# A change to a kernel

A Trainium2 kernel in raw Bass. Each change is traced through the code before it is run; then its result is given, and at the end why.

## The kernel

This version passes the check below. Parts that the changes do not touch are left out, as marked.

~~~python
from contextlib import ExitStack
from dataclasses import dataclass
import numpy as np
import concourse.bass as bass
from concourse import mybir
F32, BF16, F16, F8, I32 = (mybir.dt.float32, mybir.dt.bfloat16, mybir.dt.float16,
                           mybir.dt.float8e4, mybir.dt.int32)
ALU = mybir.AluOpType
ACT = mybir.ActivationFunctionType
AX = mybir.AxisListType
LAYERS = 12
CLEAR_BEFORE = (2, 5, 8)
# ... lines 13 to 41 left out
    def sem(self, name):
        sem = self.nc.alloc_semaphore(f"{self.name}_{name}")
        Scope.sems.append(sem)
        return sem
# ... lines 46 to 58 left out
def bcast_last(ap, n):
    return ap.unsqueeze(2).broadcast_to([ap.shape[0], ap.shape[1], n])
# ... lines 61 to 146 left out
class GroupNorm:
# ... lines 148 to 176 left out
    def pe_transpose(self, nc, pe, cm, nT, g):
# ... lines 178 to 180 left out
        for n, b in enumerate(range(part.start, part.stop)):
# ... lines 182 to 189 left out
def residual_norm(nc, cm, name, y, nT_ps):
    PART = B // 2
    with Scope(nc, name) as sc:
# ... lines 193 to 197 left out
        with nc.Block() as block:
            @block.vector
            def _(dve):
                for n, half in enumerate(halves):
# ... lines 202 to 208 left out
                for n, half in enumerate(halves):
# ... lines 210 to 214 left out
            def _(pool):
                for n, half in enumerate(halves):
# ... lines 217 to 224 left out
            def _(act):
                for n, half in enumerate(halves):
# ... lines 227 to 236 left out
def attention(nc, cm, layers, project=True, src="x", distances=None, then=None, busy=False):
# ... lines 238 to 248 left out
    with Scope(nc, "_".join(l.name for l in layers)) as sc:
# ... lines 250 to 284 left out
        (zero_set, consts_set, skip_set, qk_mm, qk_set, turn_set, v_mm, v_set, scores_mm, max_set, diff_set, prob_set,
         turn_mm, turn_copied, weigh_mm, sums_set, sums_mm, recip_set, o_set, oT_mm, oT_set, y_mm) = (
            sc.sem(n) for n in ("zero_set", "consts_set", "skip_set", "qk_mm", "qk_set", "turn_set", "v_mm", "v_set",
                                "scores_mm", "max_set", "diff_set", "prob_set", "turn_mm", "turn_copied", "weigh_mm",
                                "sums_set", "sums_mm", "recip_set", "o_set", "oT_mm", "oT_set", "y_mm"))
# ... lines 290 to 302 left out
        with nc.Block() as block:
            @block.gpsimd
            def _(pool):
# ... lines 306 to 320 left out
                def spread_keys(b):
# ... lines 322 to 328 left out
                    pool.tensor_tensor(km[b % 2][:], bcast_mid(k_flat[:], HH), bcast_last(cm.col("head4"), S),
# ... lines 330 to 572 left out
            def _(dve):
# ... lines 574 to 576 left out
                def copy_qk(b):
# ... lines 578 to 581 left out
                    if spec(b).rope:
# ... lines 583 to 591 left out
                        if b < FIRST:
# ... lines 593 to 596 left out
                            nc.vector.tensor_tensor(km[b % 2][:], bcast_mid(k_flat[:], HH),
                                                    bcast_last(cm.col("head4"), S), ALU.mult).then_inc(qk_set, 1)
# ... lines 599 to 605 left out
                    elif spec(b).bias:
                        nc.vector.tensor_scalar(q[b % 2][:], qk_ps[:, 0, :], w(b, "bq"), None, ALU.add)
                        nc.vector.scalar_tensor_tensor(
                            out=km[b % 2][:], in0=bcast_mid(qk_ps[:, 1, :], HH), scalar=w(b, "bk"),
                            in1=bcast_last(cm.col("head4"), S), op0=ALU.add, op1=ALU.mult).then_inc(qk_set, 1)
                    else:
                        nc.vector.tensor_copy(q[b % 2][:], qk_ps[:, 0, :])
                        nc.vector.tensor_tensor(km[b % 2][:], bcast_mid(qk_ps[:, 1, :], HH),
                                                bcast_last(cm.col("head4"), S), ALU.mult).then_inc(qk_set, 1)
                def prefix_constants():
                    nc.vector.tensor_tensor(kpre[:], bcast_mid(wp("pk"), H), bcast_last(cm.col("head16"), PRE),
# ... lines 617 to 620 left out
                    for half in range(2):
                        dve.wait_ge(vown_set, half + 1)
                        nc.vector.tensor_tensor(vpre[:, half, :, :], bcast_mid(vown[:, half, :], HALF),
                                                bcast_last(cm.col("pre_head")[0:HALF * PRE, :], 32),
# ... lines 625 to 632 left out
                def maximum(b, half):
                    s, m = scores[:, half, :, :], mx[:, half, :]
                    prefix = spec(b).prefix
                    done = first_max[b] + (2 if prefix else 1) * half
                    dve.wait_ge(scores_mm, 2 * b + half + 1)
                    nc.vector.tensor_reduce(m, s, AX.X, ALU.max).then_inc(max_set, 1)
                    dve.wait_ge(max_set, done + 1)
                    if prefix:
# ... lines 641 to 643 left out
                        dve.wait_ge(max_set, done + 2)
                    if b >= 2:
                        dve.wait_ge(turn_mm, turn(b - 2, half, 1) + 1)
                    nc.vector.tensor_tensor(prob[b % 2][:, half, :, :], s, bcast_last(m, S),
                                            ALU.subtract).then_inc(diff_set, 1)
                def prefix_difference(b):
                    if spec(b).prefix:
                        if b >= 2 and spec(b - 2).prefix:
                            dve.wait_ge(turn_mm, pre_turn(b - 2) + 1)
                        nc.vector.tensor_tensor(ppre[b % 2][:].rearrange("p a h m -> p (a h) m"), pre[b % 2][:],
                                                bcast_last(mx[:].rearrange("p a h -> p (a h)"), PRE),
                                                ALU.subtract).then_inc(pre_diff, 1)
                def divide(b):
                    dve.wait_ge(sums_mm, b + 1)
                    nc.vector.reciprocal(rz[:], sums_q[:, :, DH]).then_inc(recip_set, 1)
                    dve.wait_ge(recip_set, b + 1)
                    if project:
                        after(dve, oT_mm, b)
                    nc.vector.tensor_tensor(o[:].rearrange("p (h e) -> p h e", e=DH), sums_q[:, :, 0:DH],
                                            bcast_last(rz[:], DH), ALU.mult).then_inc(o_set, 1)
# ... lines 664 to 672 left out
                for now in range(-1, T + 2):
# ... lines 674 to 693 left out
                    if inside(now - 1):
                        divide(now - 1)
# ... lines 696 to 744 left out
class DistanceAttention:
    def __init__(self, nc, cm, sc, name, mask, distances):
# ... lines 747 to 768 left out
        (self.zero_set, self.ones_set, self.restart_set, self.pad_set, self.qk_mm, self.qk_set,
         self.v_mm, self.v_set, self.scores_mm, self.max_set, self.diff_set, self.first_set, self.left_set, self.rate_set, self.product_set, self.root_set, self.effect_set,
         self.scaled_set, self.last_max, self.shift_set, self.prob_set, self.turn_mm, self.turn_copied, self.weigh_mm, self.sums_set, self.sums_mm, self.recip_set, self.o_set,
         self.oT_mm, self.oT_set, self.y_mm) = (
            sc.sem(n) for n in ("zero_set", "ones_set", "restart_set", "pad_set", "qk_mm", "qk_set", "v_mm", "v_set", "scores_mm", "max_set",
                                "diff_set", "first_set", "left_set", "rate_set", "product_set", "root_set",
                                "effect_set", "scaled_set", "last_max", "shift_set", "prob_set", "turn_mm",
                                "turn_copied", "weigh_mm", "sums_set", "sums_mm", "recip_set", "o_set", "oT_mm",
# ... lines 777 to 1055 left out
    def vector(self, dve):
# ... lines 1057 to 1088 left out
        recip_set = self.recip_set
# ... lines 1090 to 1105 left out
        def copy_qk(b):
# ... lines 1107 to 1109 left out
            nc.vector.scalar_tensor_tensor(
                out=km[b % 2][:], in0=bcast_mid(qk_ps[:, 1, :], HH), scalar=w("bk"),
                in1=bcast_last(cm.col("head4"), S), op0=ALU.add, op1=ALU.mult).then_inc(qk_set, 1)
# ... lines 1113 to 1118 left out
        def differences(b, half):
# ... lines 1120 to 1126 left out
            nc.vector.tensor_tensor(first[:, half, :, 0:S], s, bcast_last(m, S),
# ... lines 1128 to 1167 left out
        def divide(b):
            dve.wait_ge(sums_mm, b + 1)
            nc.vector.reciprocal(rz[:], sums_q[:, :, DH]).then_inc(recip_set, 1)
            dve.wait_ge(recip_set, 2 * b + 1)
            nc.vector.tensor_scalar(rz[:], rz[:], cm.col("not_first"), None, ALU.mult).then_inc(recip_set, 1)
            dve.wait_ge(recip_set, 2 * b + 2)
            after(dve, oT_mm, b)
            nc.vector.tensor_tensor(o[:].rearrange("p (h e) -> p h e", e=DH), sums_q[:, :, 0:DH],
                                    bcast_last(rz[:], DH), ALU.mult).then_inc(o_set, 1)
# ... lines 1177 to 1182 left out
        def rest():
            for now in range(B + 2):
# ... lines 1185 to 1198 left out
                if inside(now - 1):
                    divide(now - 1)
        return copy_qk, constants, differences, remaining, rest
HID0 = 4
def quantized_ffn(nc, cm):
# ... lines 1204 to 1207 left out
    with Scope(nc, name) as sc:
# ... lines 1209 to 1219 left out
        with nc.Block() as block:
# ... lines 1221 to 1270 left out
            def _(pe):
# ... lines 1272 to 1280 left out
                for u, (half, c) in enumerate(UNITS):
# ... lines 1282 to 1295 left out
def expert_ffn(nc, cm, out, out_stored):
# ... lines 1297 to 1299 left out
    with Scope(nc, name) as sc:
# ... lines 1301 to 1312 left out
        names = ("logit_mm", "v", "exp_set", "shareT_mm", "h_mm", "relu_set", "h_set", "spread_mm", "weighted",
                 "y_mm")
        (logit_mm, v, exp_set, shareT_mm, h_mm, relu_set, h_set, spread_mm, weighted, y_mm) = (sc.sem(n) for n in names)
# ... lines 1316 to 1318 left out
        with nc.Block() as block:
# ... lines 1320 to 1367 left out
            def _(act):
                act.wait_ge(v, LESS_READY)
                nc.scalar.activation(ex[:], ex[:], ACT.Exp).then_inc(exp_set, 1)
                for u, (half, c) in enumerate(UNITS):
# ... lines 1372 to 1377 left out
            def _(dve):
                done = [0]
                def step(ins):
                    done[0] += 1
                    ins.then_inc(v, 1)
                    dve.wait_ge(v, done[0])
                cm.need(dve, "const")
                step(nc.vector.tensor_copy(sel[:], bcast_last(cm.ident[0:EXPERTS, 0:EXPERTS], EF)))
# ... lines 1386 to 1389 left out
                done[0] += B
                dve.wait_ge(v, done[0])
                step(nc.vector.tensor_tensor(ex[:, :, 0:EXPERTS], logit[:], bcast_last(top[:, :, 0], EXPERTS),
                                             ALU.subtract))
                step(nc.vector.tensor_tensor(ex[:, :, EXPERTS], top[:, :, 1], top[:, :, 0], ALU.subtract))
                assert done[0] == LESS_READY
                step(nc.vector.tensor_tensor(high[:], logit[:], bcast_last(top[:, :, 1], EXPERTS), ALU.is_ge))
                dve.wait_ge(exp_set, 1)
                step(nc.vector.tensor_scalar(den[:], ex[:, :, EXPERTS], 1.0, None, ALU.add))
                step(nc.vector.reciprocal(den[:], den[:]))
                step(nc.vector.tensor_tensor(whole[:], ex[:, :, 0:EXPERTS], bcast_last(den[:], EXPERTS), ALU.mult))
                step(nc.vector.tensor_scalar(whole[:], whole[:], 1.0, None, ALU.is_ge))
                step(nc.vector.tensor_tensor(whole[:], whole[:], high[:], ALU.mult))
                assert done[0] == SHARES_READY
                dve.wait_ge(shareT_mm, 1)
                step(nc.vector.tensor_copy(shareT[:], nT_ps[0:EXPERTS, :, :].rearrange("p b t -> p (b t)")))
                for u, (half, c) in enumerate(UNITS):
# ... lines 1407 to 1436 left out
def gated_ffn(nc, cm):
    name = "l2f"
    HALF = N // 2
    with Scope(nc, name) as sc:
# ... lines 1441 to 1464 left out
        with nc.Block() as block:
            @block.vector
            def _(dve):
                done = [0]
                def step(ins):
                    done[0] += 1
                    ins.then_inc(v, 1)
                def settle():
                    dve.wait_ge(v, done[0])
# ... lines 1474 to 1635 left out
DI, CH, ST = 256, 2, 16
TAPS = 4
def state_space(nc, cm):
    name = "l2a"
    with Scope(nc, name) as sc:
# ... lines 1641 to 1667 left out
        dt_mm, low_set, exp_set, ln_set, dt_set, bc_mm, bc_set, part, parts_set = (
            sc.sem(n) for n in ("dt_mm", "low_set", "exp_set", "ln_set", "dt_set", "bc_mm", "bc_set", "part", "parts_set"))
# ... lines 1670 to 1677 left out
        by_pool = [s < ST - 1 and half == 1 for s, c, half in units]
        own = [by_pool[:n].count(by_pool[n]) for n in range(len(units))]
# ... lines 1680 to 1690 left out
        with nc.Block() as block:
            @block.gpsimd
            def _(pool):
# ... lines 1694 to 1702 left out
                for n, (s, c, half) in enumerate(units):
                    if by_pool[n]:
# ... lines 1705 to 1719 left out
            def _(pe):
                cm.need(pe, name)
                def convolve(c, h):
                    out = bank(c, h).rearrange("p (b t) -> p b t", t=S)
                    for n, k in enumerate((1, 0, 2, 3)):
# ... lines 1725 to 1762 left out
                for i, (c, h) in enumerate(by_chunk):
# ... lines 1764 to 1808 left out
                for i, (c, h) in enumerate(by_chunk):
                    pe.wait_ge(uT_set, i + 1)
                    nc.tensor.matmul(acc_ps[c][:, halves[h]], skip[:, c, :], part_of(xc, c, h), start=True, stop=False)
                for n in range(len(units) + 1):
                    if n + 2 < len(units):
                        inputs(n + 2)
                    if n:
# ... lines 1816 to 1821 left out
                        if not by_pool[n - 1]:
# ... lines 1823 to 1832 left out
            def _(act):
                cm.need(act, name)
                for i, (c, h) in enumerate(by_half):
# ... lines 1836 to 1838 left out
                def exponentials(h):
                    for m in range(CH):
                        act.wait_ge(low_set, CH * h + m + 1)
                        nc.scalar.activation(low[:, m, batches[h], :], low[:, m, batches[h], :],
                                             ACT.Exp).then_inc(exp_set, 1)
                exponentials(0)
                act.wait_ge(prep_set, 1)
                for i, (c, h) in enumerate(by_chunk):
# ... lines 1847 to 1850 left out
                act.wait_ge(exp_set, 2 * CH)
# ... lines 1852 to 1907 left out
            def _(dve):
                cm.need(dve, name)
                done = [0]
                def step(ins):
                    done[0] += 1
                    ins.then_inc(prep, 1)
                    dve.wait_ge(prep, done[0])
                taps = cm.col("l2a_conv").rearrange("p (c k) -> p c k", k=TAPS + 1)
                step(nc.vector.tensor_tensor(taps_b[:], taps[:, :, 0:TAPS], bcast_last(in_b[:, 0:CH], TAPS), ALU.mult))
# ... lines 1917 to 1923 left out
                nc.vector.tensor_copy(sel[:], bcast_last(cm.col("sel32")[0:96, :], 128)).then_inc(sel_set, 1)
                for i, (c, h) in enumerate(by_half):
# ... lines 1926 to 1938 left out
                for i, (m, h) in enumerate(by_half):
# ... lines 1940 to 1951 left out
                for i, (c, h) in enumerate(by_chunk):
# ... lines 1953 to 1962 left out
                def scan(n):
# ... lines 1964 to 1967 left out
                    after(dve, pool_weighed if by_pool[n] else hc_set, own[n] - 1)
                    nc.vector.tensor_tensor_scan(hs_pool[own[n] % 2] if by_pool[n] else hs[:, own[n] % 2, :],
# ... lines 1970 to 1989 left out
                for n in range(len(units)):
# ... lines 1991 to 1994 left out
                    if not by_pool[n]:
# ... lines 1996 to 2016 left out
def chosen_tokens_ffn(nc, cm):
    assert B // H == 0
    name = "l1f"
    with Scope(nc, name) as sc:
# ... lines 2021 to 2029 left out
        with nc.Block() as block:
            @block.gpsimd
            def _(pool):
                cm.need(pool, "const")
                for n, half in enumerate(halves):
# ... lines 2035 to 2091 left out
ROWS_K = 16
BLOCKS_K = S // ROWS_K
ORDER_K = (7, 0, 6, 1, 5, 2, 4, 3)
DONE_K = (0, 7, 1, 6, 2, 5, 4, 3)
# ... lines 2096 to 2108 left out
class LoadedAhead:
    def __init__(self, cm, sc):
        self.blocks = [sc.sb(f"rows{n}", [128, ROWS_K, J]) for n in range(ROW_BUFS)]
        self.loaded_rows = [sc.sem(f"loaded_rows{k}") for k in range(BLOCKS_K)]
        self.rows_count = [16 * B if k in ORDER_K[0:ROW_BUFS] else 16 for k in range(BLOCKS_K)]
# ... lines 2114 to 2119 left out
def mixed_scores(nc, cm, scores_dram, v_all, ahead):
    with Scope(nc, "l1p") as sc:
# ... lines 2122 to 2134 left out
        names = ("wk_in", "wv_in", "q_mm", "k_mm", "v_mm", "v_set", "sq_set", "sum_set", "clip_set", "length_set", "inv_set",
                 "normed", "qT_mm", "kT_mm", "qT_set", "kT_set", "dots_mm", "dots_act", "dots_dve",
                 "first_stored", "stored", "mem_dve", "mem_inv", "mem_mm", "clip_mem")
        (wk_in, wv_in, q_mm, k_mm, v_mm, v_set, sq_set, sum_set, clip_set, length_set, inv_set, normed, qT_mm, kT_mm,
         qT_set, kT_set, dots_mm, dots_act, dots_dve, first_stored, stored, mem_dve, mem_inv, mem_mm,
# ... lines 2140 to 2143 left out
        with nc.Block() as block:
            @block.sync
            def _(sp):
# ... lines 2147 to 2149 left out
                def load_rows(b, n):
                    k = ORDER_K[n]
# ... lines 2152 to 2154 left out
                first = slice(ROWS_K * ORDER_K[0], ROWS_K * (ORDER_K[0] + 1))
                others = slice(0, ROWS_K * ORDER_K[0])
# ... lines 2157 to 2176 left out
            def _(pe):
# ... lines 2178 to 2184 left out
                for b in range(-1, B):
# ... lines 2186 to 2208 left out
                    if b < 0:
                        pe.wait_ge(mem_dve, 4)
                        nc.tensor.transpose(d_ps[:, 0, 0:32], mem[:].rearrange("p a e -> p (a e)"),
                                            cm.ident[0:32, 0:32]).then_inc(mem_mm, 1)
# ... lines 2213 to 2217 left out
                    for f, (c0, n) in enumerate(FILLS):
# ... lines 2219 to 2232 left out
            def _(act):
# ... lines 2234 to 2236 left out
                def iteration(b, nxt, cur):
# ... lines 2238 to 2246 left out
                    if cur:
                        after(act, first_stored, 16 * (b - 1))
                        after(act, stored, 16 * (b - 1))
                        for f, (c0, n) in enumerate(FILLS):
# ... lines 2251 to 2264 left out
            def _(dve):
# ... lines 2266 to 2273 left out
                nc.vector.tensor_tensor(mem[:], mk, bcast_last(mem_norm[:], E1), ALU.mult).then_inc(mem_dve, 2)
                dve.wait_ge(mem_mm, 1)
# ... lines 2276 to 2278 left out
                    c0, n = FILLS[f]
                    dve.wait_ge(dots_mm, 3 * b + f + 1)
                    nc.vector.tensor_copy(dots[b % 2][:, 2 * c0 + 1:2 * (c0 + n):2, :],
                                          d_ps[:, 1, 0:n * J].rearrange("p (c j) -> p c j", c=n)) \
                        .then_inc(dots_dve, 1)
                def sum_squares(b, n):
                    dve.wait_ge(sq_set, 2 * b + 1 + n)
                    after(dve, normed, 2 * b)
                    nc.vector.tensor_reduce(norm[:, n, :], heads(squares[:, n, :]), AX.X, ALU.add).then_inc(sum_set, 1)
                def iteration(b, nxt, cur):
                    if cur:
                        dve.wait_ge(kT_mm, b + 1)
                        nc.vector.tensor_copy(kT[:, :, MEM:], kT_ps.rearrange("p (c t) -> p c t", c=TCH)) \
                            .then_inc(kT_set, 1)
                    if nxt:
                        sum_squares(b + 1, 0)
                    if cur:
                        after(dve, first_stored, 16 * (b - 1))
                        after(dve, stored, 16 * (b - 1))
                        copy_dots(b, 0)
                    if nxt:
                        sum_squares(b + 1, 1)
                        dve.wait_ge(sum_set, 2 * b + 4)
                        nc.vector.tensor_scalar(norm[:], norm[:], 1e-24, None, ALU.max).then_inc(clip_set, 1)
                    if cur:
                        copy_dots(b, 1)
                    if nxt:
                        dve.wait_ge(length_set, b + 2)
                        nc.vector.reciprocal(norm[:], norm[:]).then_inc(inv_set, 1)
                        dve.wait_ge(inv_set, b + 2)
                        nc.vector.tensor_tensor(qn[:], heads(q_ps[:]), bcast_last(norm[:, 0, :], E1),
                                                ALU.mult).then_inc(normed, 1)
                    if cur:
                        copy_dots(b, 2)
                    if nxt:
                        nc.vector.tensor_tensor(kn[:], heads(k_ps[:]), bcast_last(norm[:, 1, :], E1),
                                                ALU.mult).then_inc(normed, 1)
                for b in range(-1, B):
                    iteration(b, b + 1 < B, b >= 0)
                gated.dve_quantize(nc, dve, cm)
def block_width(k):
    return ROWS_K * (k + 1) + MEM
def mix_rows(k):
    n = 512 // block_width(k)
    return max(m for m in (1, 2, 4, 8, 16) if m <= n)
ROW_BUFS = 3
class GatedWeights:
    def __init__(self, sc):
        self.wmax, self.ws, self.wi = sc.sb("gw_max", [128, BLOCKS]), sc.sb("gw_s", [128, BLOCKS]), sc.sb("gw_i", [128, BLOCKS])
        self.step = sc.sem("gw_step")
    def dve_quantize(self, nc, dve, cm):
        cm.need(dve, "l2f")
        w = cm.col("l2f_w").rearrange("p (n k) -> p n k", k=BLOCK)
        nc.vector.tensor_reduce(self.wmax[:], w, AX.X, ALU.max, apply_absolute_value=True).then_inc(self.step, 1)
        dve.wait_ge(self.step, 1)
        nc.vector.tensor_scalar(self.ws[:], self.wmax[:], 1.0 / 7.0, 1e-12, ALU.mult, ALU.max).then_inc(self.step, 1)
        dve.wait_ge(self.step, 2)
        nc.vector.reciprocal(self.wi[:], self.ws[:]).then_inc(self.step, 1)
        dve.wait_ge(self.step, 3)
        nc.vector.tensor_tensor(w, w, bcast_last(self.wi[:], BLOCK), ALU.mult).then_inc(self.step, 1)
        dve.wait_ge(self.step, 4)
        nc.vector.tensor_scalar(w, w, ROUND, -ROUND, ALU.add, ALU.add).then_inc(self.step, 1)
        dve.wait_ge(self.step, 5)
        nc.vector.tensor_scalar(w, w, -8.0, 7.0, ALU.max, ALU.min).then_inc(self.step, 1)
        dve.wait_ge(self.step, 6)
        nc.vector.tensor_tensor(w, w, bcast_last(self.ws[:], BLOCK), ALU.mult).then_inc(self.step, 1)
        dve.wait_ge(self.step, 7)
def mixed_weights(nc, cm, scores_dram, mem_dram, mixed, ahead):
    with Scope(nc, "l1w") as sc:
        mix_ps = [sc.ps(f"mix_ps{n}", [128, 512]) for n in range(4)]
        at_ps = [sc.ps(f"at_ps{n}", [128, 4, 128]) for n in range(2)]
        mem_ps = sc.ps("mem_ps", [128, 512])
        pre, post = cm.col("l1a_pre"), cm.col("l1a_post")
        low = cm.col("same_batch").rearrange("p (i e) -> p i e", e=8)
        long_a, long_b = (sc.sb(n, [128, ROWS_K * block_width(k)]) for n, k in (("score_a", 7), ("score_b", 6)))
        held = {7: long_a[:], 5: long_a[:], 3: long_a[:], 6: long_b[:], 4: long_b[:], 0: cm.taps, 1: cm.taps, 2: cm.taps}
        held_last = {5: 7, 3: 5, 4: 6, 1: 0, 2: 1}
        blocks, loaded_rows, rows_count = ahead.blocks, ahead.loaded_rows, ahead.rows_count
        rows_in = {k: blocks[n] for k, n in ROWS_IN.items()}
        minus = sc.sb("minus", [128, ROWS_K * J])
# ... lines 2359 to 2373 stand in the diff
        fills = [ROWS_K // mix_rows(k) for k in ORDER_K]
        filled = [sum(fills[:n]) for n in range(BLOCKS_K + 1)]
        padded = [sum(1 for k in ORDER_K[:n + 1] if block_width(k) < J) for n in range(BLOCKS_K)]
        with nc.Block() as block:
            @block.sync
            def _(sp):
                for k, earlier in ROWS_BEHIND:
                    r = slice(ROWS_K * k, ROWS_K * (k + 1))
                    sp.wait_ge(at_mm, (ROWS_K // 4) * (done[earlier] + 1))
                    sp.dma_start(rows_in[k][:], scores_dram.rearrange("b g i j -> (b g) i j")[:, r, :]) \
                        .then_inc(loaded_rows[k], 16)
                sp.wait_ge(mem_set, BLOCKS_K)
                sp.dma_start(mem_dram, mem_w[:]).then_inc(mem_stored, 16)
                for part in range(2):
                    p = slice(64 * part, 64 * part + 64)
                    sp.dma_start(ahead.mem_v[p, :], cm.A["l1a_mv"][:, part * 512:part * 512 + 512]).then_inc(ahead.mem_v_in, 16)
                sp.wait_ge(mem_stored, 16)
                for part in range(2):
                    p = slice(64 * part, 64 * part + 64)
                    sp.dma_start(ahead.mem_w[p, :, :], mem_dram.rearrange("(b h) m i -> (h m) b i", b=B)) \
# ... lines 2394 to 2401 stand in the diff
                    pool.wait_ge(mix_set, filled[n + 1])
                    if n == 0:
                        pool.wait_ge(minus_set, 2)
                    part = scores_of(k)[:, :, w - ROWS_K:]
# ... lines 2406 to 2411 stand in the diff
                def mix(k):
                    n, w, m = begun[k], block_width(k), mix_rows(k)
                    pe.wait_ge(loaded_rows[k], rows_count[k])
                    for f in range(fills[n]):
                        u = filled[n] + f
                        if u >= 4:
                            pe.wait_ge(mix_set, u - 3)
                        i = f * m
                        nc.tensor.matmul(mix_ps[u % 4][:, 0:m * w], pre, rows_in[k][:, i:i + m, 0:w], start=True,
# ... lines 2421 to 2427 stand in the diff
                    nc.tensor.matmul(mem_ps[:, 0:MEM * ROWS_K], post, weights[:, :, 0:MEM].rearrange("p i m -> p m i"),
                                     start=True, stop=True).then_inc(mem_mm, 1)
                    for f in range(ROWS_K // 4):
                        u = (ROWS_K // 4) * n + f
                        if u >= 2:
                            pe.wait_ge(at_set, u - 1)
                        for i in range(4):
                            mm = nc.tensor.matmul(at_ps[u % 2][:, i, :], weights[:, 4 * f + i, MEM:], post,
                                                  start=True, stop=True)
                        mm.then_inc(at_mm, 1)
                mix(7)
                mix(0)
                mix(6)
                mix_again(0)
                mix(1)
                mix_again(7)
                mix(5)
                mix_again(1)
                mix(2)
                mix_again(6)
                mix(4)
                mix_again(2)
                mix(3)
                mix_again(5)
                mix_again(4)
                mix_again(3)
            @block.scalar
            def _(act):
# ... lines 2456 to 2462 stand in the diff
                        nc.scalar.activation(held[k][:, f * m * w:(f + 1) * m * w], mix_ps[u % 4][:, 0:m * w],
                                             ACT.Copy).then_inc(mix_set, 1)
                def exponentials(k):
                    act.wait_ge(neg_set, begun[k] + 1)
                    act.wait_ge(causal_set, begun[k] + 1)
                    s, e, cut = scores_of(k), weights_of(k), cut_rows(k)
                    for i in range(ROWS_K):
                        last = nc.scalar.activation(e[:, i, :], s[:, i, :], ACT.Exp, bias=neg_max[:, k, i:i + 1],
                                                    accum_out=None if i in cut else total[:, k, i:i + 1])
                    last.then_inc(exp_set, 1)
                def copy_again(k):
                    n = done[k]
                    act.wait_ge(mem_mm, n + 1)
                    nc.scalar.activation(mem_w[:, :, ROWS_K * k:ROWS_K * (k + 1)],
                                         mem_ps[:, 0:MEM * ROWS_K].rearrange("p (m i) -> p m i", m=MEM),
                                         ACT.Copy).then_inc(mem_set, 1)
                    for f in range(ROWS_K // 4):
                        u = (ROWS_K // 4) * n + f
                        act.wait_ge(at_mm, u + 1)
                        i = ROWS_K * k + 4 * f
                        nc.scalar.activation(mixed[:, :, i:i + 4], at_ps[u % 2][:].rearrange("p i h -> p h i"),
                                             ACT.Copy).then_inc(at_set, 1)
                copy_mixed(7)
                copy_mixed(0)
                exponentials(7)
                exponentials(0)
                copy_mixed(6)
                copy_again(0)
                copy_mixed(1)
                exponentials(6)
                copy_again(7)
                exponentials(1)
                copy_mixed(5)
                copy_again(1)
                copy_mixed(2)
                exponentials(5)
                copy_again(6)
                exponentials(2)
                copy_mixed(4)
                copy_again(2)
                exponentials(4)
                copy_again(5)
                copy_mixed(3)
                exponentials(3)
                copy_again(4)
                copy_again(3)
            @block.vector
            def _(dve):
                cm.need(dve, "l1a")
                nc.vector.scalar_tensor_tensor(out=pre, in0=pre, scalar=QK_SCALE, in1=cm.col("same_batch"),
                                               op0=ALU.mult, op1=ALU.mult).then_inc(mats_set, 1)
                nc.vector.tensor_tensor(post, post, cm.col("same_batch"), ALU.mult).then_inc(mats_set, 2)
                dve.wait_ge(mats_set, 3)
                n_kth = n_kept = n_taken = n_minus = n_bound = 0
                round_found, round_taken = {}, {}
                def maximum(k):
                    dve.wait_ge(causal_set, begun[k] + 1)
                    nc.vector.tensor_reduce(neg_max[:, k, :], scores_of(k), AX.X, ALU.max).then_inc(max_set, 1)
                    dve.wait_ge(max_set, begun[k] + 1)
                    nc.vector.tensor_scalar(neg_max[:, k, :], neg_max[:, k, :], -1.0, None, ALU.mult).then_inc(neg_set, 1)
# ... lines 2523 to 2531 stand in the diff
                           (4, 1): (maximum, 3)}
                for k in (7, 6, 5, 4, 3):
                    s, e, cut, neg = scores_of(k), weights_of(k), cut_rows(k), block_of(minus, k)
                    keys = {i: ROWS_K * k + i + 1 + MEM for i in cut}
                    def negate(first, last):
                        nc.vector.tensor_scalar(neg[:, first:last, :], s[:, first:last, :], -1.0, None,
                                                ALU.mult).then_inc(minus_set, 1)
                    if k < 7:
                        dve.wait_ge(kth, n_kth)
                        dve.wait_ge(kept, n_kept)
                        negate(cut[0], ROWS_K)
                        n_minus += 1
                        dve.wait_ge(minus_set, n_minus)
                    for r in range(max(keys[i] - TOPK for i in cut) // 8 + 1):
                        for i in cut:
                            if k == 7 and r == 0 and i % (ROWS_K // 2) == 0:
                                dve.wait_ge(mix_set, filled[1] * (i + ROWS_K // 2) // ROWS_K)
                                negate(i, i + ROWS_K // 2)
                                n_minus += 1
                                dve.wait_ge(minus_set, n_minus)
                            if r <= (keys[i] - TOPK) // 8:
                                if r:
                                    dve.wait_ge(taken, round_taken[i])
                                nc.vector.max(low[:, i, :], neg[:, i, 0:keys[i]]).then_inc(kth, 1)
                                n_kth += 1
                                round_found[i] = n_kth
                        if k == 7 and r == 0:
                            maximum(7)
                        for i in cut:
                            if r < (keys[i] - TOPK) // 8:
                                dve.wait_ge(kth, round_found[i])
                                nc.vector.match_replace(out=neg[:, i, 0:keys[i]], in_to_replace=low[:, i, :],
                                                        in_values=neg[:, i, 0:keys[i]],
                                                        imm_value=LOWEST).then_inc(taken, 1)
                                n_taken += 1
                                round_taken[i] = n_taken
                        if (k, r) in between:
                            step, other = between[k, r]
                            step(other)
                    dve.wait_ge(kth, n_kth)
                    nc.vector.tensor_scalar(low[:, cut[0]:, :], low[:, cut[0]:, :], -1.0, None,
                                            ALU.mult).then_inc(bound_set, 1)
                    n_bound += 1
                    dve.wait_ge(bound_set, n_bound)
                    dve.wait_ge(exp_set, begun[k] + 1)
                    for i in cut:
                        at = (keys[i] - TOPK) % 8
                        nc.vector.scalar_tensor_tensor(
                            out=e[:, i, 0:keys[i]], in0=s[:, i, 0:keys[i]], scalar=low[:, i, at:at + 1],
                            in1=e[:, i, 0:keys[i]], op0=ALU.is_ge, op1=ALU.mult,
                            accum_out=total[:, k, i:i + 1]).then_inc(kept, 1)
                        n_kept += 1
                    dve.wait_ge(kept, n_kept)
                    finish(k)
def mixed_output(nc, cm, mixed, v_all, ahead):
    with Scope(nc, "l1o") as sc:
        o_ps = [sc.ps(f"o_ps{n}", [128, 1024]) for n in range(2)]
        g_ps = sc.ps("g_ps", [128, 1024])
        y_ps, nT_ps = sc.ps("y_ps", [128, 512]), sc.ps("nT_ps", [128, 512])
        ln = LayerNorm(sc)
        tap_weights = TapWeights(sc)
        wg, wo, mem_v, mem_w = ahead.wg, ahead.wo, ahead.mem_v, ahead.mem_w
        gate, og = sc.sb("gate", [128, TCH, S]), sc.sb("og", [128, TCH, S])
        names = ("wo_set", "g_mm", "g_add", "g_set", "o_mm", "og_set", "y_mm")
        (wo_set, g_mm, g_add, g_set, o_mm, og_set, y_mm) = (sc.sem(n) for n in names)
        flat = lambda z: z[:].rearrange("p c t -> p (c t)")
        chunk = lambda z, c: z[:, c * 128:(c + 1) * 128]
        with nc.Block() as block:
            @block.sync
            def _(sp):
                sp.dma_start(cm.taps, cm.A["l2a_taps"]).then_inc(cm.taps_loaded, 16)
            @block.gpsimd
            def _(pool):
                with pool.Fori(0, B) as b:
                    ln.pool_store(pool, cm, b)
            @block.tensor
            def _(pe):
                pe.wait_ge(ahead.wg_in, 16)
                def gates(b):
                    if b:
# ... lines 2612 to 2661 left out
            def _(dve):
                dve.wait_ge(ahead.wo_in, 16)
                nc.vector.tensor_tensor(wo, wo, bcast_last(cm.col("l1a_hs"), D), ALU.mult).then_inc(wo_set, 1)
                def bias(b):
# ... lines 2666 to 2668 left out
                    nc.vector.tensor_tensor(gate[:], g_ps[:].rearrange("p (c t) -> p c t", c=TCH),
                                            bcast_last(cm.col("l1a_bg"), S), ALU.add).then_inc(g_add, 1)
# ... lines 2671 to 2733 left out
        sem = lambda name: ctx.enter_context(nc.semaphore(name))
# ... lines 2735 to 2926 left out
~~~

## The check

Each version is built for the chip and then run in the instruction-level simulator with its race detector on. The run must end, and the outputs must be finite and agree with the reference within bounds. A version can fail by a data race, a semaphore race, a deadlock, NaN or inf, wrong values, a read of memory that it has not written, or a refusal by the build. The simulator fills memory that was never written with NaN and refuses most reads of bytes that still belong to an earlier tile.

## Change 1, to the kernel above

~~~diff
--- before.py
+++ after.py
@@ -2359,15 +2359,16 @@
         neg_max, total = sc.sb("neg_max", [128, BLOCKS_K, ROWS_K]), sc.sb("total", [128, BLOCKS_K, ROWS_K])
         mem_w = sc.sb("mem_w", [128, MEM, S])
         names = ("pad_set", "mats_set", "mix_mm", "mix_set", "causal_set", "max_set", "neg_set",
-                 "exp_set", "minus_set", "kth", "taken", "bound_set", "kept", "recip_set", "weights_set", "at_mm", "at_set", "mem_mm",
+                 "exp_set", "minus_set", "kth", "taken", "bound_set", "kept", "recip_set", "weights_set", "last_weights", "at_mm", "at_set", "mem_mm",
                  "mem_set", "mem_stored")
         (pad_set, mats_set, mix_mm, mix_set, causal_set, max_set, neg_set, exp_set, minus_set, kth,
-         taken, bound_set, kept, recip_set, weights_set, at_mm, at_set, mem_mm, mem_set, mem_stored) = (sc.sem(n) for n in names)
+         taken, bound_set, kept, recip_set, weights_set, last_weights, at_mm, at_set, mem_mm, mem_set, mem_stored) = (sc.sem(n) for n in names)
         begun = {k: n for n, k in enumerate(ORDER_K)}
         done = {k: n for n, k in enumerate(DONE_K)}
         def block_of(buf, k):
             w = block_width(k)
             return buf[:, 0:ROWS_K * w].rearrange("p (i j) -> p i j", i=ROWS_K)
+        by_pool = DONE_K[:BLOCKS_K - 2]
         scores_of = lambda k: block_of(held[k], k)
         weights_of = lambda k: rows_in[k][:, :, 0:block_width(k)]
         cut_rows = lambda k: [i for i in range(ROWS_K) if ROWS_K * k + i + 1 + MEM > TOPK]
@@ -2394,8 +2395,8 @@
                         .then_inc(ahead.mem_w_in, 16)
             @block.gpsimd
             def _(pool):
-                for n, k in enumerate(ORDER_K):
-                    w = block_width(k)
+                def prepare(k):
+                    n, w = begun[k], block_width(k)
                     if w < J:
                         pool.wait_ge(loaded_rows[k], rows_count[k])
                         pool.memset(rows_in[k][:, :, w:], 0.0).then_inc(pad_set, 1)
@@ -2406,6 +2407,24 @@
                     pool.affine_select(out=part, in_=part, compare_op=ALU.is_ge, fill=LOWEST, base=0,
                                        pattern=[[1, ROWS_K], [-1, ROWS_K]], channel_multiplier=0) \
                         .then_inc(causal_set, 1)
+                def divide(k):
+                    pool.wait_ge(recip_set, done[k] + 1)
+                    pool.tensor_tensor(weights_of(k), weights_of(k), bcast_last(total[:, k, :], block_width(k)),
+                                       ALU.mult).then_inc(weights_set, 1)
+                prepare(7)
+                prepare(0)
+                prepare(6)
+                divide(0)
+                prepare(1)
+                divide(7)
+                prepare(5)
+                divide(1)
+                prepare(2)
+                divide(6)
+                prepare(4)
+                divide(2)
+                divide(5)
+                prepare(3)
             @block.tensor
             def _(pe):
                 pe.wait_ge(mats_set, 3)
@@ -2421,7 +2440,10 @@
                                          stop=True).then_inc(mix_mm, 1)
                 def mix_again(k):
                     n, weights = done[k], rows_in[k]
-                    pe.wait_ge(weights_set, n + 1)
+                    if k in by_pool:
+                        pe.wait_ge(weights_set, n + 1)
+                    else:
+                        pe.wait_ge(last_weights, n + 1 - len(by_pool))
                     after(pe, pad_set, padded[begun[k]])
                     if n:
                         pe.wait_ge(mem_set, n)
@@ -2456,7 +2478,7 @@
                 def copy_mixed(k):
                     n, w, m = begun[k], block_width(k), mix_rows(k)
                     if k in held_last:
-                        act.wait_ge(weights_set, done[held_last[k]] + 1)
+                        act.wait_ge(recip_set, done[held_last[k]] + 1)
                     for f in range(fills[n]):
                         u = filled[n] + f
                         act.wait_ge(mix_mm, u + 1)
@@ -2523,9 +2545,10 @@
                 def finish(k):
                     dve.wait_ge(exp_set, begun[k] + 1)
                     nc.vector.reciprocal(total[:, k, :], total[:, k, :]).then_inc(recip_set, 1)
-                    dve.wait_ge(recip_set, done[k] + 1)
-                    nc.vector.tensor_tensor(weights_of(k), weights_of(k), bcast_last(total[:, k, :], block_width(k)),
-                                            ALU.mult).then_inc(weights_set, 1)
+                    if k not in by_pool:
+                        dve.wait_ge(recip_set, done[k] + 1)
+                        nc.vector.tensor_tensor(weights_of(k), weights_of(k), bcast_last(total[:, k, :], block_width(k)),
+                                                ALU.mult).then_inc(last_weights, 1)
                 between = {(7, 1): (maximum, 0), (7, 4): (finish, 0), (7, 6): (maximum, 6),
                            (6, 1): (maximum, 1), (6, 4): (finish, 1), (6, 5): (maximum, 5),
                            (5, 1): (maximum, 2), (5, 3): (finish, 2), (5, 4): (maximum, 4),
~~~

### Trace

1. The hunks in order.
 - Names: `last_weights` is added after `weights_set` in both the string tuple and the unpacking. `by_pool = DONE_K[:BLOCKS_K - 2]` is new.
 - Pool: the loop over `ORDER_K` becomes `prepare(k)`. A new `divide(k)` reads `total` and rewrites `rows_in[k]`, and fourteen calls interleave the two.
 - PE: `mix_again` waits on `weights_set` or `last_weights`.
 - ACT: `copy_mixed` waits on `recip_set` instead of `weights_set`.
 - DVE: `finish` keeps the reciprocal, and multiplies only for blocks outside `by_pool`.

2. Tables. `ORDER_K = (7, 0, 6, 1, 5, 2, 4, 3)` gives `begun` 7:0, 0:1, 6:2, 1:3, 5:4, 2:5, 4:6, 3:7. `DONE_K = (0, 7, 1, 6, 2, 5, 4, 3)` gives `done` 0:0, 7:1, 1:2, 6:3, 2:4, 5:5, 4:6, 3:7. From `BLOCKS_K = S // ROWS_K` and eight entries, `by_pool` is (0, 7, 1, 6, 2, 5). DVE keeps 4 and 3.

3. Do the counts agree with the issue orders? DVE calls `finish` for 0 at (7,4), 7 at the loop end, 1 at (6,4), 6, 2 at (5,3), 5, 4, 3. That is `DONE_K`, so `recip_set` reaches `done[k] + 1` exactly at block k. Pool divides 0, 7, 1, 6, 2, 5, so `weights_set` goes 1 to 6 in the same order. For block 4, PE waits `last_weights` for 6+1-6 = 1; for block 3, 7+1-6 = 2. DVE increments it for 4 and then 3. Each semaphore has one incrementing engine, whose queue the Trainium skill's PSUM page calls strict FIFO for VectorE and GpSimdE. The counts match.

4. `prepare` is called 7, 0, 6, 1, 5, 2, 4, 3, which is `ORDER_K`. So `causal_set` and `pad_set` keep their meanings, `padded[begun[k]]` included. `n, w = begun[k], block_width(k)` supplies both names that the rest of the body uses, and `n == 0` still selects block 7.

5. Can Pool's `divide` read unfinished weights? Before it, writers of the columns of `rows_in[k]` that `divide` reads are the DMA, ACT's `exponentials(k)` and, for cut blocks, DVE's `scalar_tensor_tensor`. `finish` begins `dve.wait_ge(exp_set, begun[k] + 1)`. The main loop has `dve.wait_ge(kept, n_kept)` before `finish(k)`. The reciprocal follows both waits on DVE, and `divide` waits for its increment. For block 0, not in the cut loop, only the `exp_set` wait is needed. `total[:, k, :]` is ordered by that same `recip_set`; other engines meanwhile write other k slices of it. The read is covered.

6. Who touches the weights afterwards? PE reads after `weights_set` `n + 1`, attached to the Pool multiply itself. Reloads of the buffer wait `at_mm` for `(ROWS_K // 4) * (done[earlier] + 1)`, hence after the matmuls, hence after the divide. `ROWS_BEHIND` itself is left out. The pad memset covers columns `w:`, while the divide covers `0:block_width(k)`: disjoint bytes. For a reused buffer the memset waits on `loaded_rows[k]`, which follows that chain. The Pool-core hazard that the Trainium skill's GPSIMD page warns of needs a read across another core's partitions; `divide` stays in its own partitions, and its inputs come from ACT and DVE.

7. ACT's weaker wait: could `copy_mixed(5)` overwrite `long_a` while block 7's scores are still read? The moved multiply reads `weights_of` and `total`, never `held`. Score readers are `maximum` (closed by `dve.wait_ge(max_set, ...)`), `negate` (closed by `minus_set`), the masked `scalar_tensor_tensor` (closed by `kept` before the reciprocal), `exponentials` on ACT (closed by `exp_set` in `finish`), and Pool's `affine_select` (closed by `causal_set`). All precede `recip_set` 2. The same holds for 3 after 5 (6), 4 after 6 (4), 1 after 0 (1) and 2 after 1 (3). The wait is strong enough.

8. Deadlock, first trips. Pool does `prepare` 7, 0, 6, needing ACT copies 7, 0, 6. ACT's exponentials 7 and 0 precede copy 6 and need `maximum(7)` at round 0 and `maximum(0)` at (7,1), which need only causal 1 and 2. `divide(0)` needs `finish(0)` at (7,4), which needs `exp_set` 2: available. `maximum(6)` at (7,6) needs causal 3, already before `divide(0)`. PE then runs `mix_again(0)`, block 1 loads, and `prepare(1)` follows.

9. Middle trips. `divide(7)` needs `finish(7)`, which needs nothing later from Pool. DVE's (6,1) needs causal 4, from `prepare(1)`, before `divide(7)`. ACT does exponentials 6, `copy_again(7)` (after `divide(7)`), exponentials 1, copy 5. `finish(1)` at (6,4) needs `exp_set` 4, and `maximum(5)` at (6,5) needs `prepare(5)`, fed by copy 5. `divide(1)` lets `mix_again(1)` and `copy_again(1)` run before copy 2 and `prepare(2)`. `divide(6)` needs `finish(6)`, with no dependence on block 2's maximum. ACT's `copy_again(6)` then frees exponentials 2.

10. Last trips. `prepare(4)` needs copy 4, behind exponentials 2, whose `neg_set` 6 comes from (5,1) after `prepare(2)`. `finish(2)` at (5,3) needs `exp_set` 6; `maximum(4)` at (5,4) needs `prepare(4)`, which stands before `divide(2)`. Is putting `divide(5)` before `prepare(3)` a cycle? `finish(5)` precedes DVE's block 4 loop, and `maximum(3)` is at (4,1), after it. On ACT, exponentials 4 and `copy_again(5)` stand before copy 3; `copy_again(5)` needs `mix_again(5)`, which needs `divide(5)`. So this order is exactly what `prepare(3)` requires; reversed, it would have been circular. PE's `mix(3)` stands before `mix_again(5)` and needs `mix_again(2)`'s buffer release, available after `divide(2)`. Its bank waits are untouched, with ACT and PE orders unchanged. Blocks 4 and 3 then finish on DVE with its own waits. No cycle.

11. Legality. `pool.tensor_tensor` has operands in SBUF only (`blocks` and `total` are `sc.sb`), shapes [128, 16, w] with a broadcast last dimension; Pool already runs that form in `spread_keys`. The in-place output has the same pattern as its input. One more semaphore is added among about twenty here; the allocator's body is partly left out, but other scopes in the file name more.

12. Neighbours on DVE: after the reciprocal for a `by_pool` block, the next DVE instructions work on `minus`, `low` or another block's data. No later DVE line reads that block's `total`, so dropping the `recip_set` wait there exposes nothing.

13. Weighing. No fault was found in the counts, the order or the operands. The riskiest new access is Pool's in-place rewrite of `rows_in[k]` between DVE's masking and PE's matmuls. It is closed by `pool.wait_ge(recip_set, done[k] + 1)` on one side and `pe.wait_ge(weights_set, n + 1)` on the other. The forecast is that the version passes.

Verdict before the run: it passes the check (chance of passing: 94 in 100).

### Result

The version passed the check. It also gave the right result on a Trainium2 chip.

## Why change 1 passed

A near version deadlocked:

~~~text
DeadlockException: Deadlock detected!
simulate(): machine quiescent with 18 timeline(s) still parked — deadlock:
  core 0 I-4240: parked on SemWait { wait: SyncWait { sync_type: semaphore, id: 193, ant_name: Some("l1w_mem_set"), wait_mode: sem_ge_imm, wait_value: Some(8), wait_reg: None }, receive_overhead_ns: 0 }
  core 0 I-4304: parked on SemWait { wait: SyncWait { sync_type: semaphore, id: 177, ant_name: Some("l1w_mix_set"), wait_mode: sem_ge_imm, wait_value: Some(29), wait_reg: None }, receive_overhead_ns: 8 }
[cut]
~~~

From that version to this one:

~~~diff
--- before.py
+++ after.py
@@ -2424,6 +2424,6 @@
                 prepare(4)
                 divide(2)
+                divide(5)
                 prepare(3)
-                divide(5)
             @block.tensor
             def _(pe):
~~~

The riskiest place is the end of the Pool queue, which serves two roles: `prepare(k)` feeds the scores to ACT, and `divide(k)` feeds the weights to PE. `prepare(3)` waits `mix_set` for `filled[n + 1]`, so for ACT's `copy_mixed(3)`. On ACT, `copy_again(5)` stands earlier and waits `mem_mm`, which `mix_again(5)` on PE increments. That in turn waits `weights_set` for `done[5] + 1` = 6, which `divide(5)` produces. `divide(5)` therefore has to be issued before `prepare(3)`, and here it is.

The near version has them swapped. Its message parks one wait on `l1w_mix_set` for 29, likely `prepare(3)`, since 29 fits `filled[8]` (the width `MEM` is not printed). The wait on `l1w_mem_set` for 8 is `sp.wait_ge(mem_set, BLOCKS_K)`, downstream of the missing copies. The shown part of the message does not name the rest of the cycle; the code does.

Data order holds too: `pool.wait_ge(recip_set, done[k] + 1)` follows DVE's `exp_set` and `kept` waits, and PE waits on the Pool multiply's own increment. The deciding rule, that in-order queues must not wait on work queued behind themselves, comes from the code, with the Trainium skill's PSUM page giving strict FIFO for GpSimdE.

The trace in hindsight. The forecast was right. Step 10 decided it: it asked whether `divide(5)` before `prepare(3)` closes a cycle, found the ACT and PE links, and said "reversed, it would have been circular", which the near run bears out. Step 10's "needs `mix_again(2)`'s buffer release" rests on the left-out `ROWS_BEHIND`, as does part of step 6, which says so. Step 11 leaves the semaphore budget to a partly left-out allocator; the pass settles that the build accepts it, and the chip run gave the right result. The recounted tables, `weights_set` 1 to 6 and `last_weights` 1 and 2, hold.

To carry over. When work moves to an in-order queue that also feeds the engines consuming that work, follow each moved wait through every engine's issue order back to its own queue, the last blocks included.
